# Last image's inverse node degrees sent through DRAM instead of spread by matmul, and its scaled blocks split in three

A Trainium2 kernel in raw Bass, reviewed for correctness before it was run.

## The reference

~~~python
import numpy as np
import jax
import jax.numpy as jnp
def _softmax(x, axis=-1):
    return jax.nn.softmax(x, axis=axis)
def _gelu(x):
    return jax.nn.gelu(x, approximate=True)
def _silu(x):
    return jax.nn.silu(x)
def _sigmoid(x):
    return jax.nn.sigmoid(x)
def _layernorm(x, axis=-1, eps=1e-05):
    m = jnp.mean(x, axis=axis, keepdims=True)
    v = jnp.var(x, axis=axis, keepdims=True)
    return (x - m) / jnp.sqrt(v + eps)
def _scatter_add(tgt, idx, src, axis=0):
    return tgt.at[idx].add(src)
def _segment_sum(src, seg, n):
    return jax.ops.segment_sum(src, seg, n)
kernel_name = 'mk_conv_preact_d1_conv_nchw256_r2_ec796a'
def setup_inputs(seed: int=0):
    np.random.seed(seed)
    _w = jnp.asarray
    def _rec_inputs():
        import jax
        import jax.numpy as jnp
        _gk = jax.random.key(seed)
        x = -0.0002928 + 1 * jax.random.normal(jax.random.fold_in(_gk, 1), (4, 128, 32, 32), jnp.float32)
        return x
    x = _rec_inputs()
    def _L0_conv_setup():
        import jax, jax.numpy as jnp
        import numpy as np
        THRESHOLD = 10.0
        K = 24
        EPS = 1e-09
        BN_EPS = 1e-05
        key = jax.random.key(seed)
        k0, k1, k2, k3 = jax.random.split(key, 4)
        B, C, H, W = (4, 128, 32, 32)
        x = jax.random.normal(k0, (B, C, H, W), jnp.float32)
        fc_w = jax.random.normal(k1, (C, C), jnp.float32) * (1.0 / np.sqrt(C))
        fc_b = jax.random.normal(k2, (C,), jnp.float32) * 0.01
        dist_w = jax.random.normal(k3, (32, C), jnp.float32) * (1.0 / np.sqrt(C))
        bn_gamma = jnp.ones((C,), jnp.float32)
        bn_beta = jnp.zeros((C,), jnp.float32)
        return {'x': x, 'fc_w': fc_w, 'fc_b': fc_b, 'dist_w': dist_w, 'bn_gamma': bn_gamma, 'bn_beta': bn_beta}
    _L0_conv_all = _L0_conv_setup()
    _L0_conv_in = {k: v for k, v in _L0_conv_all.items() if k in ('fc_w', 'fc_b', 'dist_w', 'bn_gamma', 'bn_beta')}
    del _L0_conv_all
    return {'x': x, 'L0_conv_fc_w': _L0_conv_in['fc_w'], 'L0_conv_fc_b': _L0_conv_in['fc_b'], 'L0_conv_dist_w': _L0_conv_in['dist_w'], 'L0_conv_bn_gamma': _L0_conv_in['bn_gamma'], 'L0_conv_bn_beta': _L0_conv_in['bn_beta']}
def reference(x, L0_conv_fc_w, L0_conv_fc_b, L0_conv_dist_w, L0_conv_bn_gamma, L0_conv_bn_beta):
    import jax
    import jax.numpy as jnp
    def _L0_conv_ref(x, fc_w, fc_b, dist_w, bn_gamma, bn_beta):
        import jax, jax.numpy as jnp
        import numpy as np
        THRESHOLD = 10.0
        K = 24
        EPS = 1e-09
        BN_EPS = 1e-05
        B, C, H, W = x.shape
        N = H * W
        x_flat = x.reshape(B, C, N).transpose(0, 2, 1)
        emb = jnp.einsum('bnc,ec->bne', x_flat, dist_w)
        sq = jnp.sum(emb * emb, axis=-1)
        d2 = sq[:, :, None] + sq[:, None, :] - 2.0 * jnp.einsum('bne,bme->bnm', emb, emb)
        dist = jnp.sqrt(jnp.clip(d2, 0.0))
        _, idx = jax.lax.top_k(-dist, K)
        bi = jnp.arange(B)[:, None, None]
        ni = jnp.arange(N)[None, :, None]
        knn_mask = jnp.zeros((B, N, N), bool).at[bi, ni, idx].set(True)
        adj = knn_mask & (dist <= THRESHOLD)
        adj = adj | jnp.eye(N, dtype=bool)[None]
        adj_f = adj.astype(x.dtype)
        X_lin = x_flat @ fc_w.T + fc_b
        Dv = jnp.clip(jnp.sum(adj_f, axis=2), EPS, None)
        De = jnp.clip(jnp.sum(adj_f, axis=1), EPS, None)
        H_De_inv = adj_f / De[:, None, :]
        S = H_De_inv @ adj_f.transpose(0, 2, 1) / Dv[:, :, None]
        out_flat = S @ X_lin + x_flat
        out = out_flat.transpose(0, 2, 1).reshape(B, C, H, W)
        mean = jnp.mean(out, axis=(0, 2, 3))
        var = jnp.var(out, axis=(0, 2, 3))
        o = (out - mean[None, :, None, None]) * jax.lax.rsqrt(var[None, :, None, None] + BN_EPS)
        o = o * bn_gamma[None, :, None, None] + bn_beta[None, :, None, None]
        return o * jax.nn.sigmoid(o)
    def _gn(v, G=32, eps=1e-05):
        B_, C_, H_, W_ = v.shape
        g = v.reshape(B_, G, C_ // G, H_, W_)
        m = jnp.mean(g, axis=(2, 3, 4), keepdims=True)
        s = jnp.var(g, axis=(2, 3, 4), keepdims=True)
        return ((g - m) / jnp.sqrt(s + eps)).reshape(v.shape)
    def _ln_c(v, eps=1e-06):
        m = jnp.mean(v, axis=1, keepdims=True)
        s = jnp.var(v, axis=1, keepdims=True)
        return (v - m) / jnp.sqrt(s + eps)
    def _ln_t(v, eps=1e-05):
        m = jnp.mean(v, axis=-1, keepdims=True)
        s = jnp.var(v, axis=-1, keepdims=True)
        return (v - m) / jnp.sqrt(s + eps)
    def _to_tokens(v):
        B_, C_, H_, W_ = v.shape
        return v.reshape(B_, C_, H_ * W_).transpose(0, 2, 1)
    def _from_tokens(t, like):
        B_, C_, H_, W_ = like.shape
        return t.transpose(0, 2, 1).reshape(B_, C_, H_, W_)
    x = x + _L0_conv_ref(_gn(x), L0_conv_fc_w, L0_conv_fc_b, L0_conv_dist_w, L0_conv_bn_gamma, L0_conv_bn_beta)
    return x
_drawn_inputs = setup_inputs
def setup_inputs(seed=0):
    import zlib
    import numpy as np
    out = dict(_drawn_inputs(seed))
    spreads = {'L0_conv_bn_gamma': (1.0, 0.2), 'L0_conv_bn_beta': (0.0, 0.1)}
    factors = {}
    for name, (base, spread) in spreads.items():
        noise = np.random.default_rng([zlib.crc32(name.encode()), seed]).standard_normal(out[name].shape)
        drawn = base * np.exp(spread * noise) if base else spread * noise
        out[name] = jnp.asarray(drawn.astype(out[name].dtype))
    for name, factor in factors.items():
        out[name] = (out[name] * factor).astype(out[name].dtype)
    return out
~~~

## The kernel before

This version passed the check below.

Parts that the change does not touch are left out, as marked.

~~~python
from contextlib import ExitStack
import concourse.bass as bass
from concourse import mybir
from concourse.alu_op_type import AluOpType as ALU
import numpy as np
ACT = mybir.ActivationFunctionType
AX = mybir.AxisListType
F32 = mybir.dt.float32
BF16 = mybir.dt.bfloat16
F32R = mybir.dt.float32r
I32 = mybir.dt.int32
P = 128
B, C, N, E = 4, 128, 1024, 32
TILES = N // P
ALL = B * TILES
HALF = N // 2
TH = TILES // 2
PIECES = 3
T_PIECES = 2
NEAREST = 24
CHUNK = 64
CHUNKS = N // CHUNK
GROUP = 4
GN_EPS, BN_EPS = 1e-5, 1e-5
assert GN_EPS == BN_EPS
KEYS = 10
HS = TILES
HTS = 5
NEAR = 18
SCALE_AT = {TILES + 5: 0, 2 * TILES + 5: 1, 3 * TILES + 3: 2}
THRS = 8
FLAGS = 3
XBUFS = 3
AHEAD = 4
SCALE_STEPS = {1: 4, 2: 4, 3: 3}
EMB_STEPS = {1: 1, 6: 2, 11: 3}
X_MIDDLE = {0: (0, 0), 1: (0, 1), 5: (1, 0), 6: (1, 1), 10: (2, 0), 13: (2, 1), 20: (3, 0), 21: (3, 1)}
X_LOW = {0: (0, 0), 1: (0, 1), 5: (1, 0), 6: (1, 1), 11: (2, 0), 14: (2, 1), 20: (3, 0), 21: (3, 1)}
WIDEN_STEPS = [{7: (0, 1), 8: (2, 3), 9: (4, 5), 11: (6,), 12: (7,)}] * 2 +\
    [{7: (0, 1), 8: (2, 3), 12: (4, 5, 6, 7)}, {6: (0, 1), 7: (2, 3)}]
X_STEPS = {3: [(1, 0)], 4: [(1, 1)], 8: [(2, 0)], 9: [(2, 1)], 18: [(3, 0), (3, 1)]}
X_DRAINS = {0: [(0, 0), (0, 1)], 4: [(1, 0)], 5: [(1, 1)], 9: [(2, 0)], 10: [(2, 1)], 18: [(3, 0), (3, 1)]}
T_BLOCKS = HALF // (C + 1)
T_BANKS = -(-TILES // T_BLOCKS)
ROWS = E + 2
SECOND = P // 2
TURN = 3 * E
LAST_IN = -float(np.nextafter(np.float32(100), np.float32(200))) / 2
FIRST_OUT = -float(np.nextafter(np.float32(-2 * LAST_IN), np.float32(200))) / 2
UNDER = P - 0.5
UNDER_BITS = int(np.float32(UNDER).view(np.int32))
STEEP = 2.0 ** 80
KEY_SCALE = float(np.nextafter(np.float32(1), np.float32(0))) * STEEP
SELF_NOISE = 2.0 ** -11
SELF_MOST = 49.0
LOWEST = -3.0e38
HIGHEST = -1.0e-20
C_GROUP, C_IDENT, C_SQ, C_LR = 0, P, 2 * P, 3 * P
C_ONE = C_LR + 4
C_END = C_ONE + 1
def constants():
# ... lines 62 to 71 left out
    return c
def halves():
    return [(h, slice(h * HALF, (h + 1) * HALF)) for h in range(2)]
def build(nc, x, fc_wT, fc_b, dist_wide, gamma, beta, const, norm_rows, inv_rows, out):
    ctx = ExitStack()
    with ctx:
        def sb(name, shape, dt=F32):
            return ctx.enter_context(nc.sbuf_tensor(name, shape, dt))
        def ps(name, shape, dt=F32):
            return ctx.enter_context(nc.psum_tensor(name, shape, dt))
        def sem(name):
            return ctx.enter_context(nc.semaphore(name))
# ... lines 84 to 122 left out
        H = sb("H", [P, HS, N], BF16)
        HT = sb("HT", [P, HTS, TILES, P], BF16)
# ... lines 125 to 130 left out
        tp = sb("tp", [P, T_PIECES, N], F32R)
        dvb = sb("dvb", [P, 2, N])
        prod = sb("prod", [P, 2, HALF])
        bn_st = sb("bn_st", [P, B * 2 + 1, 6])
        bn_mv = sb("bn_mv", [P, 2])
        centre = sb("centre", [P, 2])
        bn_s = sb("bn_s", [P, 4])
        pg = ps("pg", [P, 2, HALF])
        pt = ps("pt", [P, T_BANKS, HALF])
        po = ps("po", [P, 2, HALF])
        misc = ps("misc", [P, HALF])
        names = ("const_in d_in w_in x_in0 x_in1 x_in23 out_done setup ones_cols gstat gmean gdm gvar gsd gscale "
                 "xn0_ready xn_ready filled drained po_filled po_drained e_sq n_filled l_made r_made norm_out "
                 "x_hi x_cast x_res x_mid "
                 "x_lo limited signed marked flagged flag_read noise_made key_used h_ready h_used bank_summed t_scaled t_hi "
                 "t_lo widened widened_last gvar_in bn_var rdv_ready turned inv_copied rdv_out dvb_in spread dvb_made o_ready o_used y_ready step slow_step stats_done bn_sd "
                 "bn_affine silu_done summed filler_set").split()
        s = {n: sem("s_" + n) for n in names}
        norm_in = [sem(f"s_norm_in{b}") for b in range(B)]
        ht_in = [sem(f"s_ht_in{i}") for i in range(HTS)]
        def x_cols(b, t, q, wide=C):
            at = q * C + (q > 0)
            return xp[:, b % XBUFS, t, at:at + wide]
        T_GROUPS = [[(0, 3), (3, 1)], [(4, 2), (6, 2)]]
        def flag_at(g, n):
            row = g % FLAGS * (E)
            return misc[row:row + 1, 0:n]
        def least_at(g):
            row = g % FLAGS * (E)
            return least[row:row + 1, 0:1]
        g_sums = [misc, misc, pt[:, 0, :]]
        block = ctx.enter_context(nc.Block())
        first_pairs = [("key", 0, t) for t in range(AHEAD)]
        def pairs_of_step(b, t):
            got = []
            k = b * TILES + t + AHEAD
# ... lines 167 to 170 left out
            return got
        pair = {f: p for p, f in enumerate(first_pairs + [f for b in range(B) for t in range(TILES)
                                                           for f in pairs_of_step(b, t)])}
        po_pair = {("emb", 0): 0, ("x", 0): 1, ("emb", 1): 2, ("x", 1): 3, ("emb", 2): 4, ("x", 2): 5, ("emb", 3): 6}
        def x_bank(b, h):
            return (po if ("x", b) in po_pair else pg)[:, h, :]
        GATHER = {(b, t): (b - 1, 8) for b in range(1, B - 1) for t in (5, 6, 7)}
        GATHER.update({(2, 0): (0, 8), (B - 1, 3): (1, 8)})
        GATHER.update({(B - 1, 4): (B - 2, 12), (B - 1, 5): (B - 2, 12), (B - 1, 6): (B - 2, 8)})
        GROUPS = [(a, a + 1) for a in range(0, ALL - 6, 2)] + [(a,) for a in range(ALL - 6, ALL)]
        LEAD = {g[0]: i for i, g in enumerate(GROUPS)}
        TAIL_OF = {g[-1]: i for i, g in enumerate(GROUPS)}
        RELEASE = {k: [] for k in range(ALL + 1)}
# ... lines 184 to 190 left out
        SCATTER = {k: [] for k in range(ALL)}
# ... lines 192 to 198 left out
        WIDEN = {k: [] for k in range(ALL)}
# ... lines 200 to 208 left out
        FIRST = [(0, HALF // 2), (HALF // 2, HALF), (HALF, N)]
        SILUS = [(b, a, z) for b in range(B) for a, z in (FIRST if b == 0 else parts(b) if b == B - 1 else [(0, N)])]
        SUMS = [(b, a, z) for b in range(B) for a, z in (FIRST if b == 0 else parts(b))]
# ... lines 212 to 214 left out
        def _(sp):
            sp.dma_start(x_sb[:, 0, 0:HALF], x[0, :, 0:HALF]).then_inc(s["x_in0"], 16)
            sp.dma_start(cst[:, :], const).then_inc(s["const_in"], 16)
            sp.wait_ge(s["x_in0"], 32)
            sp.dma_start(x_sb[:, 1, :], x[1]).then_inc(s["x_in1"], 16)
            sp.dma_start(x_sb[:, 2:B, :], x[2:B].rearrange("b c n -> c b n")).then_inc(s["x_in23"], 16)
            def norms_out(b):
                sp.wait_ge(s["r_made"], b + 1)
                sp.dma_start(norm_rows[b, :].rearrange("(h n) -> h n", h=2),
                             right[E:SECOND + E + 1:SECOND, b % 2, :]).then_inc(s["norm_out"], 16)
            def norms_in(b):
                sp.wait_ge(s["norm_out"], 16 * (b + 1))
                sp.dma_start(nsq[:, b, :], norm_rows[b, :].rearrange("(t p) -> p t", p=P),
                             allow_slow_non_contiguous=True).then_inc(norm_in[b], 16)
            def inverse_out(b):
                sp.wait_ge(s["inv_copied"], b + 1)
                sp.dma_start(inv_rows[b, :].rearrange("(t p) -> t p", p=P), inv[TURN:TURN + TILES, b % 2, :])\
                    .then_inc(s["rdv_out"], 16)
            def inverse_in(b):
                if b > 1:
                    sp.wait_ge(s["o_used"], 2 * (b - 1))
                sp.wait_ge(s["rdv_out"], 16 * (b + 1))
                sp.dma_start(dvb[:, b % 2, :], inv_rows[b:b + 1, :].to_broadcast([P, N])).then_inc(s["dvb_in"], 16)
            def transpose(b, t):
                k = b * TILES + t
                if k >= HTS:
                    sp.wait_ge(s["widened"], k - HTS + 1)
                sp.wait_ge(s["h_ready"], k + 1)
                sp.dma_start_transpose(HT[:, k % HTS, :, :], H[:, k % HS, :]).then_inc(ht_in[k % HTS], 16)
            norms_out(0)
            norms_in(0)
            norms_out(1)
            norms_in(1)
            for b in range(B):
                for t in range(TILES):
                    transpose(b, t)
                    if b > 0 and t == 1:
                        inverse_out(b - 1)
                    if b > 0 and t == 3:
                        inverse_in(b - 1)
                    for step, image in EMB_STEPS.items():
                        if image > 1 and b * TILES + t == step - 1:
                            norms_out(image)
                        if image > 1 and b * TILES + t == step:
                            norms_in(image)
            for i, (b, a, z) in enumerate(SUMS):
                sp.wait_ge(s["summed"], i + 1)
                sp.dma_start(out[b, :, a:z], y[:, b, a:z]).then_inc(s["out_done"], 16)
            sp.wait_ge(s["out_done"], 16 * len(SUMS))
        @block.tensor
        def _(pe):
            ident = cst[:, C_IDENT:C_IDENT + P]
            group = cst[:, C_GROUP:C_GROUP + P]
            sqsum = cst[:, C_SQ:C_SQ + P]
            def group_means(k, a, z):
                pe.wait_ge(s["gstat"], k + 1)
                pe.matmul(g_sums[k][:, 0:z - a], group, gn_mv[:, a:z, 0], start=True, stop=True).then_inc(s["gmean"], 1)
            def group_variances(k, a, z):
                pe.wait_ge(s["gdm"], k + 1)
                pe.matmul(g_sums[k][:, B:B + z - a], group, gn_q[:, a:z], start=True, stop=True).then_inc(s["gvar"], 1)
            def bank_free(p, h):
                if p > 0:
                    pe.wait_ge(s["drained"], 2 * (p - 1) + h + 1)
            def po_free(item, h):
                if po_pair[item] > 0:
                    pe.wait_ge(s["po_drained"], 2 * (po_pair[item] - 1) + h + 1)
            def embed(b):
# ... lines 282 to 286 left out
                for h in range(2):
                    po_free(("emb", b), h)
                    for row, half in ((0, h), (SECOND, 1 - h)):
                        rows = slice(row, row + SECOND)
                        mm = pe.matmul(po[rows, h, :], dW[:, rows], xn[:, b, half * HALF:(half + 1) * HALF], start=True,
                                       stop=False, skip_group_check=True)
                    mm.then_inc(s["po_filled"], 1)
            def norms(b):
                pe.wait_ge(s["e_sq"], b + 1)
                for h in range(2):
                    for row, half in ((0, h), (SECOND, 1 - h)):
                        rows = slice(row, row + SECOND)
                        src = slice(half * SECOND, half * SECOND + E)
                        mm = pe.matmul(po[rows, h, :], sqsum[src, rows], esq[src, :], start=False, stop=True,
                                       skip_group_check=True)
                    mm.then_inc(s["n_filled"], 1)
            def fill_x(b, h):
                if b == 0:
# ... lines 305 to 309 left out
                for i in range(TH):
                    n = h * HALF + i * P
                    mm = pe.matmul(x_bank(b, h)[:, i * C:(i + 1) * C], xn[:, b, n:n + P], wT[:, :], start=True, stop=True,
                                   skip_group_check=True)
                mm.then_inc(s["po_filled" if ("x", b) in po_pair else "filled"], 1)
            def fill_key(b, t):
                p = pair["key", b, t]
# ... lines 317 to 319 left out
                for h in range(2):
# ... lines 321 to 323 left out
                    pe.matmul(pg[:, h, :], left[rows, b % 2, at:at + P], right[rows, b % 2, :],
                              start=True, stop=True).then_inc(s["filled"], 1)
            def flag(k):
                if k not in TAIL_OF:
# ... lines 328 to 334 left out
                pe.matmul(flag_at(i, n), one_b[:, :], marks[:, a:a + n], start=True, stop=True,
                          skip_group_check=True).then_inc(s["flagged"], 1)
            def scatter(k):
                b, t = divmod(k, TILES)
                if t == 0:
                    pe.wait_ge(s["x_lo"], 2 * (b + 1))
                    if b == 0:
                        pe.wait_ge(s["ones_cols"], 1)
                        pe.wait_ge(s["gvar_in"], 1)
                    if b > 0:
                        pe.wait_ge(s["t_scaled"], 2 * b)
                pe.wait_ge(s["h_ready"], k + 1)
                for j in range(TILES):
                    lhs = H[:, k % HS, j * P:(j + 1) * P]
                    at = j % T_BLOCKS * (C + 1)
                    for q in range(PIECES):
                        wide = C + 1 if q == 0 else C
                        mm = pe.matmul(pt[:, j // T_BLOCKS, at:at + wide], lhs, x_cols(b, t, q, wide),
                                       start=(t == 0 and j % T_BLOCKS == 0 and q == 0),
                                       stop=(t == TILES - 1 and q == PIECES - 1), skip_group_check=True)
                    if k == ALL - 1 and j == T_BLOCKS - 1:
                        mm.then_inc(s["bank_summed"], 1)
                mm.then_inc(s["h_used"], 1)
            gathered = [0] * B
            def gather(b, n):
                for i in range(gathered[b], gathered[b] + n):
                    part, q, j = i // (T_PIECES * TILES), i // TILES % T_PIECES, i % TILES
                    a, z = parts(b)[part]
                    h = a // HALF
                    if q == 0 and j == 0:
                        if b == 0:
                            pe.wait_ge(s["po_drained"], 2 * po_pair["emb", B - 1] + part + 1)
                        if 0 < b < B - 1:
                            pe.wait_ge(s["o_used"], 2 * (b - 1) + part + 1)
                        pe.wait_ge(s["widened"], min(b * TILES + z // P, ALL - 1))
                        if b == B - 1 and z == N:
                            pe.wait_ge(s["widened_last"], 2)
                    if part == 0 and j % TH == 0:
                        pe.wait_ge(s[("t_hi", "t_lo")[q]], 2 * b + j // TH + 1)
                    mm = pe.matmul(out_bank(b, part), tp[:, q, j * C:(j + 1) * C], wide[:, h, j, a - h * HALF:z - h * HALF],
                                   start=(j == 0 and q == 0), stop=(j == TILES - 1 and q == T_PIECES - 1),
                                   skip_group_check=True)
                    if q == T_PIECES - 1 and j == TILES - 1:
                        mm.then_inc(s["o_ready"], 1)
                gathered[b] += n
            def turn_inverse(b):
                pe.wait_ge(s["rdv_ready"], b + 1)
                if b > 0:
                    pe.wait_ge(s["inv_copied"], b)
                pe.matmul(misc[TURN:TURN + TILES, 2 * TILES:2 * TILES + P], rdv[:, b, :], ident, start=True, stop=True,
                          skip_group_check=True).then_inc(s["turned"], 1)
            def spread_inverse(b):
                pe.wait_ge(s["rdv_ready"], b + 1)
                for h in range(2):
                    pe.wait_ge(s["drained"], 2 * (len(pair) - 1) + h + 1)
                    for i in range(TH):
                        t = h * TH + i
                        mm = pe.matmul(pg[:, h, i * P:(i + 1) * P], rdv[:, b, t:t + 1].to_broadcast([P, P]), ident,
                                       start=True, stop=True, skip_group_check=True)
                    mm.then_inc(s["spread"], 1)
            def keep_busy(n):
                for i in range(n):
                    pe.matmul(pt[:, 1, :], filler[:, 0:P], filler[:, :], start=True, stop=True,
                              skip_group_check=True)
            pe.wait_ge(s["filler_set"], 1)
            keep_busy(12)
            pe.wait_ge(s["const_in"], 16)
            group_means(0, 0, 1)
            keep_busy(2)
            group_variances(0, 0, 1)
            keep_busy(4)
            embed(0)
# ... lines 407 to 418 left out
            for b in range(B):
                for t in range(TILES):
# ... lines 421 to 434 left out
                    if k == 1:
                        group_variances(2, 2, B)
                    if b > 0 and t == SCALE_STEPS[b]:
                        turn_inverse(b - 1)
                    if (b, t) in GATHER:
                        gather(*GATHER[b, t])
                    if k > 0 and not early:
                        flag(k - 1)
                    if k < 4:
                        keep_busy(3)
            flag(ALL - 1)
            scatter(ALL - 3)
            scatter(ALL - 2)
            scatter(ALL - 1)
            spread_inverse(B - 1)
            gather(B - 1, len(parts(B - 1)) * T_PIECES * TILES)
        @block.scalar
        def _(act):
            act.dma_start(x_sb[:, 0, HALF:N], x[0, :, HALF:N]).then_inc(s["x_in0"], 16)
            act.dma_start(dW[:, :], dist_wide).then_inc(s["d_in"], 16)
            act.dma_start(wT[:, :], fc_wT).then_inc(s["w_in"], 16)
            act.dma_start(bias[:, :], fc_b).then_inc(s["w_in"], 16)
            act.dma_start(gb[:, 0:1], gamma).then_inc(s["w_in"], 16)
            act.dma_start(gb[:, 1:2], beta).then_inc(s["w_in"], 16)
            act.wait_ge(s["setup"], 1)
            act.activation(warm[:, :], eps_col[:, :], ACT.Sqrt)
            def group_sd(k, a, z):
# ... lines 462 to 489 left out
            def drain_x(b, h):
# ... lines 491 to 493 left out
                else:
                    act.wait_ge(s["filled"], 2 * pair["x", b, 0] + h + 1)
                if b > 0:
                    act.wait_ge(s["x_lo"], 2 * (b - 1) + h + 1)
                act.activation(x32[:, cols], x_bank(b, h), ACT.Copy).then_inc(s["x_hi"], 1)
                act.wait_ge(s["x_hi"], 2 * b + h + 1)
                act.sem_inc(s["po_drained" if ("x", b) in po_pair else "drained"], 1)
            def drain_key(b, t):
                p = pair["key", b, t]
                k = b * TILES + t
                for h, cols in halves():
                    act.wait_ge(s["filled"], 2 * p + h + 1)
                    if h == 0 and k >= KEYS:
                        act.wait_ge(s["key_used"], k - KEYS + 1)
                    act.activation(key[:, k % KEYS, cols], pg[:, h, :], ACT.Copy).then_inc(s["drained"], 1)
            def adjacency(k):
                b, t = divmod(k, TILES)
# ... lines 511 to 516 left out
            def mark(k):
# ... lines 518 to 520 left out
                b, t = divmod(g[0], TILES)
                at = g[0] % THRS
                act.wait_ge(s["signed"], k + 1)
                if g[0] == 0:
                    act.wait_ge(s["setup"], 5)
                if k >= THRS:
                    act.wait_ge(s["flagged"], [k - THRS in g for g in GROUPS].index(True) + 1)
                act.activation(marks[:, at:at + len(g)], cs[:, b, t:t + len(g)], ACT.Sigmoid, scale=-STEEP,
                               bias=most[:, :]).then_inc(s["marked"], 1)
            def t_high(b):
                if b > 0:
                    act.wait_ge(s["o_ready"], 2 * b)
                for h, cols in halves():
                    act.wait_ge(s["t_scaled"], 2 * b + h + 1)
                    act.activation(tp[:, 0, cols], t32[:, cols], ACT.Copy).then_inc(s["t_hi"], 1)
            def copy_inverse(b):
                if b > 1:
                    act.wait_ge(s["rdv_out"], 16 * (b - 1))
                act.wait_ge(s["turned"], b + 1)
                act.activation(inv[TURN:TURN + TILES, b % 2, :], misc[TURN:TURN + TILES, 2 * TILES:2 * TILES + P], ACT.Copy)\
                    .then_inc(s["inv_copied"], 1)
            def widen_last():
                act.wait_ge(ht_in[(ALL - 1) % HTS], 16 * ((ALL - 1) // HTS + 1))
                act.activation(wide[:, 1, TH:TILES, HALF - P:HALF], HT[:, (ALL - 1) % HTS, TH:TILES, :], ACT.Copy)\
                    .then_inc(s["widened_last"], 1)
            def spread_copy(b):
                for h, cols in halves():
                    act.wait_ge(s["spread"], h + 1)
                    act.activation(dvb[:, b % 2, cols], pg[:, h, :], ACT.Copy).then_inc(s["dvb_made"], 1)
            group_sd(0, 0, 1)
            squares(0)
            first_operands()
            drain_key(0, 0)
            group_sd(1, 1, 2)
            drain_key(0, 1)
            drain_key(0, 2)
            act.activation(warm[:, :], eps_col[:, :], ACT.Sigmoid)
            drain_key(0, 3)
            for b in range(B):
                for t in range(TILES):
                    k = b * TILES + t
                    if k > 0:
                        adjacency(k - 1)
                        mark(k - 1)
                    if b > 0 and t == SCALE_STEPS[b] + 1:
                        t_high(b - 1)
                    if b > 0 and t == SCALE_STEPS[b] + 1:
                        copy_inverse(b - 1)
                    if k + AHEAD < ALL:
                        drain_key((k + AHEAD) // TILES, (k + AHEAD) % TILES)
                    if k - 2 in EMB_STEPS:
                        operands(EMB_STEPS[k - 2], 1)
                    if k in EMB_STEPS:
                        squares(EMB_STEPS[k])
                    if k - 1 in EMB_STEPS:
                        operands(EMB_STEPS[k - 1], 0)
                    for bb, h in X_DRAINS.get(k, []):
                        drain_x(bb, h)
            adjacency(ALL - 1)
            mark(ALL - 1)
            t_high(B - 1)
            widen_last()
            spread_copy(B - 1)
            act.activation(warm[:, :], eps_col[:, :], ACT.Silu)
            act.wait_ge(s["bn_affine"], 2)
            for b, a, z in SILUS:
                act.activation(y[:, b, a:z], y[:, b, a:z], ACT.Silu, scale=bn_s[:, 2:3],
                               bias=bn_s[:, 3:4]).then_inc(s["silu_done"], 1)
        @block.gpsimd
        def _(pool):
            pool.memset(filler[:, :], 1.0).then_inc(s["filler_set"], 1)
            pool.memset(eps_col[:, :], GN_EPS).then_inc(s["setup"], 1)
            pool.memset(minus_half[:, :], -0.5).then_inc(s["setup"], 1)
            pool.memset(one_b[:, :], 1.0).then_inc(s["setup"], 1)
            pool.memset(cwork[:, 1, CHUNKS * 8:CHUNKS * 8 + 8], LAST_IN).then_inc(s["setup"], 1)
# ... lines 596 to 617 left out
            def t_low(b):
                for h, cols in halves():
                    pool.wait_ge(s["t_hi"], 2 * b + h + 1)
                    pool.tensor_tensor(tp[:, 1, cols], t32[:, cols], tp[:, 0, cols].bitcast(F32), ALU.subtract)\
                        .then_inc(s["t_lo"], 1)
            def widen(k):
                b, t = divmod(k, TILES)
                pool.wait_ge(ht_in[k % HTS], 16 * (k // HTS + 1))
                if b > 0 and t % TH == 0:
                    pool.wait_ge(s["o_ready"], 2 * (b - 1) + t // TH + 1)
                pool.tensor_copy(wide[:, t // TH, :, t % TH * P:(t % TH + 1) * P], HT[:, k % HTS, :, :]).then_inc(s["widened"], 1)
            def widen_last():
                pool.wait_ge(ht_in[(ALL - 1) % HTS], 16 * ((ALL - 1) // HTS + 1))
                pool.tensor_copy(wide[:, 1, 0:TH, HALF - P:HALF], HT[:, (ALL - 1) % HTS, 0:TH, :]).then_inc(s["widened_last"], 1)
            def residual(b, h):
                pool.wait_ge(s["o_used"], 2 * b + h + 1)
                pool.tensor_tensor(y[:, b, h * HALF:(h + 1) * HALF], prod[:, h, :], xn[:, b, h * HALF:(h + 1) * HALF],
                                   ALU.add).then_inc(s["y_ready"], 1)
            def group_inverse():
                pool.wait_ge(s["gvar_in"], 1)
                pool.wait_ge(s["setup"], 2)
                pool.tensor_tensor(gn_rs[:, 2:B], gn_sd[:, 2:B], minus_half[:, :], ALU.pow).then_inc(s["gscale"], 1)
# ... lines 640 to 680 left out
            widen_last()
            pool.wait_ge(s["bn_var"], 1)
            pool.tensor_tensor(bn_s[:, 1:2], bn_s[:, 0:1], minus_half[:, 0:1], ALU.pow).then_inc(s["bn_sd"], 1)
        @block.vector
        def _(dve):
            chain = [0]
            def signal(ins):
                chain[0] += 1
                ins.then_inc(s["step"], 1)
                return chain[0]
            def link(ins):
                dve.wait_ge(s["step"], signal(ins))
            def group_stats(a, z):
                for b in range(a, z):
# ... lines 695 to 701 left out
            def group_scale(k, a, z):
                dve.wait_ge(s["gmean"], k + 1)
                moved = signal(dve.tensor_tensor(gn_dm[:, a:z], gn_mv[:, a:z, 0], g_sums[k][:, 0:z - a], ALU.subtract))
                signal(dve.tensor_scalar(gn_nm[:, a:z], g_sums[k][:, 0:z - a], -1.0, None, ALU.mult))
                dve.wait_ge(s["step"], moved)
                for b in range(a, z):
                    ins = dve.scalar_tensor_tensor(gn_q[:, b:b + 1], gn_dm[:, b:b + 1], gn_dm[:, b:b + 1],
# ... lines 709 to 713 left out
            def candidates(k, chunks):
                if 0 in chunks:
                    dve.wait_ge(s["drained"], 2 * pair["key", k // TILES, k % TILES] + (1 if k == 0 else 2))
                for c in chunks:
                    if k == 0 and c == CHUNKS // 2:
                        dve.wait_ge(s["drained"], 2 * pair["key", 0, 0] + 2)
                    ins = dve.max(cand[:, k % 2, c, :], key[:, k % KEYS, c * CHUNK:(c + 1) * CHUNK])
                if CHUNKS - 1 in chunks:
                    signal(ins)
            def search(k):
                def ahead(first, end):
                    if k + 1 < ALL:
                        candidates(k + 1, range(first, end))
                src = cand[:, k % 2, :, :].rearrange("p c e -> p (c e)")
                if k == 0:
                    dve.wait_ge(s["setup"], 4)
                dve.wait_ge(s["step"], chain[0])
                for r in range(2):
                    found = signal(dve.max(top[:, k % THRS, r, :], src))
                    ahead(4 * r, 4 * r + 2)
                    dve.wait_ge(s["step"], found)
                    replaced = signal(dve.match_replace(cwork[:, r, 0:CHUNKS * 8], top[:, k % THRS, r, :], src, 2 * FIRST_OUT))
                    ahead(4 * r + 2, 4 * r + 4)
                    dve.wait_ge(s["step"], replaced)
                    src = cwork[:, r, 0:CHUNKS * 8]
                found = signal(dve.max(top[:, k % THRS, 2, :], cwork[:, 1, :]))
                ahead(8, 10)
                dve.wait_ge(s["step"], found)
                limit(k)
                if k in SCALE_AT:
# ... lines 744 to 775 left out
            def pick(k):
# ... lines 777 to 779 left out
                def then(ins):
                    steps[0] += 1
                    ins.then_inc(s["slow_step"], 1)
                    dve.wait_ge(s["slow_step"], steps[0])
                then(dve.tensor_scalar(keyc, keyc, 0.0, FIRST_OUT, ALU.min, ALU.max))
                src = keyc
# ... lines 786 to 793 left out
                dve.sem_clear(s["slow_step"])
            def inverse_de(first, end):
                for bank in range(first // T_BLOCKS, -(-end // T_BLOCKS)):
                    n = min(T_BLOCKS, TILES - bank * T_BLOCKS)
                    ins = dve.reciprocal(rde[:, bank * T_BLOCKS:bank * T_BLOCKS + n], pt[:, bank, C:n * (C + 1):C + 1])
                link(ins)
            def scale_blocks(j, n):
                blocks = pt[:, j // T_BLOCKS, j % T_BLOCKS * (C + 1):(j % T_BLOCKS + n) * (C + 1)]
                return dve.tensor_tensor(t32[:, j * C:(j + n) * C].rearrange("p (j c) -> p j c", c=C),
                                         blocks.rearrange("p (j c) -> p j c", c=C + 1)[:, :, 0:C],
                                         rde[:, j:j + n].unsqueeze(2).to_broadcast([P, n, C]), ALU.mult)
            def scale_t(b):
                if b > 0:
                    dve.wait_ge(s["t_lo"], 2 * b)
                    dve.wait_ge(s["t_hi"], 2 * b)
                if b == B - 1:
                    dve.wait_ge(s["bank_summed"], 1)
                    inverse_de(0, T_BLOCKS)
                    scale_blocks(*T_GROUPS[0][0])
                dve.wait_ge(s["h_used"], TILES * (b + 1))
                inverse_de(T_BLOCKS if b == B - 1 else 0, TILES)
                for h, groups in enumerate(T_GROUPS):
                    for j, n in groups:
                        if b < B - 1 or j > 0:
                            ins = scale_blocks(j, n)
                    ins.then_inc(s["t_scaled"], 1)
            def split_last_t(b):
                for h, cols in halves():
                    dve.wait_ge(s["t_hi"], 2 * b + h + 1)
                    dve.tensor_tensor(tp[:, 1, cols], t32[:, cols], tp[:, 0, cols].bitcast(F32), ALU.subtract)\
                        .then_inc(s["t_lo"], 1)
            def invert_dv(b):
                dve.reciprocal(rdv[:, b, :], cs[:, b, :]).then_inc(s["rdv_ready"], 1)
            def out_part(b, i):
                a, z = parts(b)[i]
                dve.wait_ge(s["o_ready"], 2 * b + i + 1)
                if b > 0:
                    dve.wait_ge(s["y_ready"], 2 * (b - 1) + a // HALF + 1)
                if b < B - 1:
                    dve.wait_ge(s["dvb_in"], 16 * (b + 1))
                else:
                    dve.wait_ge(s["dvb_made"], a // HALF + 1)
                dve.tensor_tensor(prod[:, a // HALF, a % HALF:a % HALF + z - a],
                                  out_bank(b, i), dvb[:, b % 2, a:z], ALU.mult)\
                    .then_inc(s["o_used"], 1)
            def y_stats(b, h):
                dve.wait_ge(s["y_ready"], 2 * b + h + 1)
                return dve.bn_stats(bn_st[:, 2 * b + h, :], y[:, b, h * HALF:(h + 1) * HALF])
            dve.memset(xp[:, :, :, C:C + 1], 1.0).then_inc(s["ones_cols"], 1)
            dve.wait_ge(s["x_in0"], 32)
            dve.wait_ge(s["step"], group_stats(0, 1))
            group_moments(0, 1)
            group_scale(0, 0, 1)
            group_inverse(0, 0, 1)
            dve.wait_ge(s["gscale"], 1)
            for h, cols in halves():
                dve.tensor_scalar(xn[:, 0, cols], x_sb[:, 0, cols], gn_nm[:, 0:1], gn_rs[:, 0:1], ALU.add, ALU.mult)\
                    .then_inc(s["xn0_ready"], 1)
            dve.wait_ge(s["x_in1"], 16)
            dve.wait_ge(s["step"], group_stats(1, 2))
            group_moments(1, 2)
            dve.wait_ge(s["n_filled"], 1)
# ... lines 856 to 861 left out
            group_inverse(1, 1, 2)
            dve.wait_ge(s["step"], group_stats(3, B))
            group_moments(2, B)
            for b in range(B):
                for t in range(TILES):
# ... lines 867 to 870 left out
                    if k == 2:
                        dve.wait_ge(s["gvar"], 3)
                        dve.tensor_scalar(gn_sd[:, 2:B], g_sums[2][:, B:B + 2], GN_EPS, None, ALU.add).then_inc(s["gvar_in"], 1)
                    for g in RELEASE[k]:
                        release(g)
# ... lines 876 to 892 left out
            for i, (a, z) in enumerate(parts(B - 1)):
                out_part(B - 1, i)
                dve.wait_ge(s["o_used"], 2 * (B - 1) + i + 1)
                link(dve.tensor_tensor(y[:, B - 1, a:z], prod[:, a // HALF, a % HALF:a % HALF + z - a],
                                       xn[:, B - 1, a:z], ALU.add))
                ins = dve.bn_stats(bn_st[:, 2 * (B - 1) + i, :], y[:, B - 1, a:z])
            link(ins)
            dve.bn_aggr(bn_mv[:, :], bn_st[:, :, :]).then_inc(s["stats_done"], 1)
            dve.wait_ge(s["w_in"], 16 * 4)
            dve.wait_ge(s["stats_done"], 1)
            dve.tensor_scalar(bn_s[:, 0:1], bn_mv[:, 1:2], BN_EPS, None, ALU.add).then_inc(s["bn_var"], 1)
            link(dve.tensor_tensor(centre[:, 0:1], bn_mv[:, 0:1], bias[:, :], ALU.add))
            link(dve.tensor_tensor(centre[:, 1:2], bias[:, :], centre[:, 0:1], ALU.subtract))
            link(dve.tensor_tensor(centre[:, 0:1], centre[:, 1:2], gb[:, 0:1], ALU.mult))
            dve.wait_ge(s["bn_sd"], 1)
            dve.tensor_tensor(bn_s[:, 2:3], bn_s[:, 1:2], gb[:, 0:1], ALU.mult).then_inc(s["bn_affine"], 1)
            dve.scalar_tensor_tensor(bn_s[:, 3:4], centre[:, 0:1], bn_s[:, 1:2], gb[:, 1:2], ALU.mult, ALU.add)\
# ... lines 910 to 913 left out
def kernel(x, L0_conv_fc_w, L0_conv_fc_b, L0_conv_dist_w, L0_conv_bn_gamma, L0_conv_bn_beta):
# ... lines 915 to 929 left out
    args = [nc.dram_tensor(k, a.shape, mybir.dt.from_np(a.dtype), kind="ExternalInput").ap()
            for k, a in arrays.items()]
    out = nc.dram_tensor("out", (B, C, N), F32, kind="ExternalOutput").ap()
    norm_rows = nc.dram_tensor("norm_rows", (B, N), F32, kind="Internal").ap()
    inv_rows = nc.dram_tensor("inv_rows", (B, N), F32, kind="Internal").ap()
# ... lines 935 to 938 left out
~~~

## The change

The tail of the kernel is shortened. For the last image the inverse degrees are now turned, copied to `inv`, stored to `inv_rows` and broadcast back into `dvb` by two half-row DMAs, as the earlier images already do with one. This replaces the `spread_inverse` matmuls and the `spread_copy` activations. The last `t_high` also runs over three column groups, so that the first three blocks can be rounded and gathered while the rest are still being scaled.

~~~diff
--- before.py
+++ after.py
@@ -142,16 +142,17 @@
         names = ("const_in d_in w_in x_in0 x_in1 x_in23 out_done setup ones_cols gstat gmean gdm gvar gsd gscale "
                  "xn0_ready xn_ready filled drained po_filled po_drained e_sq n_filled l_made r_made norm_out "
                  "x_hi x_cast x_res x_mid "
                  "x_lo limited signed marked flagged flag_read noise_made key_used h_ready h_used bank_summed t_scaled t_hi "
-                 "t_lo widened widened_last gvar_in bn_var rdv_ready turned inv_copied rdv_out dvb_in spread dvb_made o_ready o_used y_ready step slow_step stats_done bn_sd "
+                 "t_lo widened widened_last gvar_in bn_var rdv_ready turned inv_copied rdv_out dvb_in o_ready o_used y_ready step slow_step stats_done bn_sd "
                  "bn_affine silu_done summed filler_set").split()
         s = {n: sem("s_" + n) for n in names}
         norm_in = [sem(f"s_norm_in{b}") for b in range(B)]
         ht_in = [sem(f"s_ht_in{i}") for i in range(HTS)]
         def x_cols(b, t, q, wide=C):
             at = q * C + (q > 0)
             return xp[:, b % XBUFS, t, at:at + wide]
+        LAST_T = [(0, T_BLOCKS), (T_BLOCKS, TH - T_BLOCKS), (TH, TH)]
         T_GROUPS = [[(0, 3), (3, 1)], [(4, 2), (6, 2)]]
         def flag_at(g, n):
             row = g % FLAGS * (E)
             return misc[row:row + 1, 0:n]
@@ -256,8 +257,14 @@
                         if image > 1 and b * TILES + t == step - 1:
                             norms_out(image)
                         if image > 1 and b * TILES + t == step:
                             norms_in(image)
+            inverse_out(B - 1)
+            sp.wait_ge(s["o_used"], 2 * (B - 2))
+            sp.wait_ge(s["rdv_out"], 16 * B)
+            for h, cols in halves():
+                sp.dma_start(dvb[:, (B - 1) % 2, cols], inv_rows[B - 1:B, cols].to_broadcast([P, HALF]))\
+                    .then_inc(s["dvb_in"], 16)
             for i, (b, a, z) in enumerate(SUMS):
                 sp.wait_ge(s["summed"], i + 1)
                 sp.dma_start(out[b, :, a:z], y[:, b, a:z]).then_inc(s["out_done"], 16)
             sp.wait_ge(s["out_done"], 16 * len(SUMS))
@@ -368,9 +375,12 @@
                             pe.wait_ge(s["o_used"], 2 * (b - 1) + part + 1)
                         pe.wait_ge(s["widened"], min(b * TILES + z // P, ALL - 1))
                         if b == B - 1 and z == N:
                             pe.wait_ge(s["widened_last"], 2)
-                    if part == 0 and j % TH == 0:
+                    if part == 0 and q == 0 and b == B - 1:
+                        if j in [first for first, n in LAST_T]:
+                            pe.wait_ge(s["t_hi"], 2 * b + [first for first, n in LAST_T].index(j) + 1)
+                    elif part == 0 and j % TH == 0:
                         pe.wait_ge(s[("t_hi", "t_lo")[q]], 2 * b + j // TH + 1)
                     mm = pe.matmul(out_bank(b, part), tp[:, q, j * C:(j + 1) * C], wide[:, h, j, a - h * HALF:z - h * HALF],
                                    start=(j == 0 and q == 0), stop=(j == TILES - 1 and q == T_PIECES - 1),
                                    skip_group_check=True)
@@ -382,17 +392,8 @@
                 if b > 0:
                     pe.wait_ge(s["inv_copied"], b)
                 pe.matmul(misc[TURN:TURN + TILES, 2 * TILES:2 * TILES + P], rdv[:, b, :], ident, start=True, stop=True,
                           skip_group_check=True).then_inc(s["turned"], 1)
-            def spread_inverse(b):
-                pe.wait_ge(s["rdv_ready"], b + 1)
-                for h in range(2):
-                    pe.wait_ge(s["drained"], 2 * (len(pair) - 1) + h + 1)
-                    for i in range(TH):
-                        t = h * TH + i
-                        mm = pe.matmul(pg[:, h, i * P:(i + 1) * P], rdv[:, b, t:t + 1].to_broadcast([P, P]), ident,
-                                       start=True, stop=True, skip_group_check=True)
-                    mm.then_inc(s["spread"], 1)
             def keep_busy(n):
                 for i in range(n):
                     pe.matmul(pt[:, 1, :], filler[:, 0:P], filler[:, :], start=True, stop=True,
                               skip_group_check=True)
@@ -444,10 +445,10 @@
                         keep_busy(3)
             flag(ALL - 1)
             scatter(ALL - 3)
             scatter(ALL - 2)
+            turn_inverse(B - 1)
             scatter(ALL - 1)
-            spread_inverse(B - 1)
             gather(B - 1, len(parts(B - 1)) * T_PIECES * TILES)
         @block.scalar
         def _(act):
             act.dma_start(x_sb[:, 0, HALF:N], x[0, :, HALF:N]).then_inc(s["x_in0"], 16)
@@ -529,10 +530,11 @@
                                bias=most[:, :]).then_inc(s["marked"], 1)
             def t_high(b):
                 if b > 0:
                     act.wait_ge(s["o_ready"], 2 * b)
-                for h, cols in halves():
-                    act.wait_ge(s["t_scaled"], 2 * b + h + 1)
+                for i, (j, n) in enumerate(LAST_T if b == B - 1 else [(0, TH), (TH, TH)]):
+                    cols = slice(j * C, (j + n) * C)
+                    act.wait_ge(s["t_scaled"], 2 * b + i + 1)
                     act.activation(tp[:, 0, cols], t32[:, cols], ACT.Copy).then_inc(s["t_hi"], 1)
             def copy_inverse(b):
                 if b > 1:
                     act.wait_ge(s["rdv_out"], 16 * (b - 1))
@@ -542,12 +544,8 @@
             def widen_last():
                 act.wait_ge(ht_in[(ALL - 1) % HTS], 16 * ((ALL - 1) // HTS + 1))
                 act.activation(wide[:, 1, TH:TILES, HALF - P:HALF], HT[:, (ALL - 1) % HTS, TH:TILES, :], ACT.Copy)\
                     .then_inc(s["widened_last"], 1)
-            def spread_copy(b):
-                for h, cols in halves():
-                    act.wait_ge(s["spread"], h + 1)
-                    act.activation(dvb[:, b % 2, cols], pg[:, h, :], ACT.Copy).then_inc(s["dvb_made"], 1)
             group_sd(0, 0, 1)
             squares(0)
             first_operands()
             drain_key(0, 0)
@@ -577,11 +575,11 @@
                     for bb, h in X_DRAINS.get(k, []):
                         drain_x(bb, h)
             adjacency(ALL - 1)
             mark(ALL - 1)
+            copy_inverse(B - 1)
             t_high(B - 1)
             widen_last()
-            spread_copy(B - 1)
             act.activation(warm[:, :], eps_col[:, :], ACT.Silu)
             act.wait_ge(s["bn_affine"], 2)
             for b, a, z in SILUS:
                 act.activation(y[:, b, a:z], y[:, b, a:z], ACT.Silu, scale=bn_s[:, 2:3],
@@ -808,9 +806,9 @@
                     dve.wait_ge(s["t_hi"], 2 * b)
                 if b == B - 1:
                     dve.wait_ge(s["bank_summed"], 1)
                     inverse_de(0, T_BLOCKS)
-                    scale_blocks(*T_GROUPS[0][0])
+                    scale_blocks(*T_GROUPS[0][0]).then_inc(s["t_scaled"], 1)
                 dve.wait_ge(s["h_used"], TILES * (b + 1))
                 inverse_de(T_BLOCKS if b == B - 1 else 0, TILES)
                 for h, groups in enumerate(T_GROUPS):
                     for j, n in groups:
@@ -818,9 +816,9 @@
                             ins = scale_blocks(j, n)
                     ins.then_inc(s["t_scaled"], 1)
             def split_last_t(b):
                 for h, cols in halves():
-                    dve.wait_ge(s["t_hi"], 2 * b + h + 1)
+                    dve.wait_ge(s["t_hi"], 2 * b + h + 2)
                     dve.tensor_tensor(tp[:, 1, cols], t32[:, cols], tp[:, 0, cols].bitcast(F32), ALU.subtract)\
                         .then_inc(s["t_lo"], 1)
             def invert_dv(b):
                 dve.reciprocal(rdv[:, b, :], cs[:, b, :]).then_inc(s["rdv_ready"], 1)
@@ -828,12 +826,9 @@
                 a, z = parts(b)[i]
                 dve.wait_ge(s["o_ready"], 2 * b + i + 1)
                 if b > 0:
                     dve.wait_ge(s["y_ready"], 2 * (b - 1) + a // HALF + 1)
-                if b < B - 1:
-                    dve.wait_ge(s["dvb_in"], 16 * (b + 1))
-                else:
-                    dve.wait_ge(s["dvb_made"], a // HALF + 1)
+                dve.wait_ge(s["dvb_in"], 16 * (b + 1 if b < B - 1 or a < HALF else b + 2))
                 dve.tensor_tensor(prod[:, a // HALF, a % HALF:a % HALF + z - a],
                                   out_bank(b, i), dvb[:, b % 2, a:z], ALU.mult)\
                     .then_inc(s["o_used"], 1)
             def y_stats(b, h):
~~~

## The check

The check is the build for the chip, then a run in the instruction-level simulator with its race detector on. The run must end, and the outputs must be finite and agree with the reference within bounds. The ways it can end:

A. it passes
B. a data race: two accesses to the same memory (SBUF, PSUM or DRAM) that nothing orders, a PSUM bank conflict among them
C. a semaphore race: a wait that different increments can meet, or an increment or clear that is not ordered with a wait and can change what the wait sees
D. deadlock or hang: instructions wait on each other for ever, whether the build finds the cycle, the simulator stops, or the run times out
E. NaN or inf turns up in an output or on the way
F. wrong values: finite, but they differ from the reference by more than the check allows
G. a read of memory that was never written or still holds another tile's data, or an access out of bounds
H. the build refuses the kernel: no space, an operand or instruction that the hardware rules do not allow, or a check of the builder such as low-precision accumulation
I. the chip stops the program with an error

## The review, before the run

**`t_scaled` and `t_hi` (safe).** Images 0 to 2 leave both at 6. `T_BLOCKS` is 512 // 129 = 3, so `LAST_T` is (0,3), (3,1), (4,4).
- DVE increments after blocks 0–2, after block 3 and after blocks 4–7, giving 7, 8, 9. `t_high` waits `2 * b + i + 1`, the same 7, 8, 9.
- In the gather, j = 0, 3, 4 wait for `t_hi` 7, 8, 9.
- `split_last_t` needs blocks 0–3 and then 4–7. Its `2 * b + h + 2` gives 8 and 9, and `t_lo` still ends at 7 and 8.
- `scatter` and `scale_t` of the last image wait for 6, which is unchanged.

**`tp` and `t32` reuse (safe).** `t_high` first waits `o_ready` >= 6, so image 2's gather has finished reading `tp`. `scale_t` waits for `t_lo` and `t_hi` at 6 before rewriting `t32`.

**`misc` and `inv` (safe).**
- `turn_inverse(3)` waits `inv_copied` >= 3. It writes partitions 96–103, while the flag rows sit at 0, 32 and 64, in other quadrants.
- `copy_inverse(3)` waits `rdv_out` >= 32, so `inv[:, 1]` has been stored.

**DRAM round trip and `dvb` slot (safe).** SP waits `rdv_out` >= 64 before reading `inv_rows` back. It waits `o_used` >= 4 before overwriting `dvb[:, 1]`, which image 1 used.

**Deadlock.** PE now waits for `rdv_ready` >= 4 before `scatter(ALL - 1)`. DVE's `scale_t(B - 1)` waits for `bank_summed` from that same scatter. This closes a cycle only if `invert_dv(B - 1)` stands after `scale_t(B - 1)` in the DVE lines not shown. The natural place is right after the last release. ACT's `copy_inverse` before `t_high` adds no further cycle in that case.

**PSUM.** `pg` is no longer written in the tail. The old gather never waited for `dvb_made`, so its output banks cannot have depended on `pg` being copied out.

**`dvb_in` (least trusted).** Images 0 to 2 take it to 48 with one DMA each. SP then issues two DMAs back to back, with no wait between them:

`sp.dma_start(dvb[:, (B - 1) % 2, cols], ...).then_inc(s["dvb_in"], 16)`

Both count on the one semaphore, towards 80. DVE waits between the two totals:

`dve.wait_ge(s["dvb_in"], 16 * (b + 1 if b < B - 1 or a < HALF else b + 2))`

For the first half that is 64, and it is meant to say that columns 0–511 have landed. The sixteen increments above 48 can come from either DMA, or some from each, for example eight and eight. If the second DMA finishes first, the value is 64 while the first half is still stale.

Sharing the SP queue does not help. The Trainium skill's page "DMA: Bandwidth & Descriptors" says completion is not FIFO per issuing engine, and that two DMAs in flight on one semaphore can let an intermediate wait pass early. It asks for one semaphore per slot in flight.

Only the wait for 80 is sound, but `out_part(B - 1, 0)` reads `dvb` after 64.

The rest of the kernel avoids this shape:
- `norm_in` has one semaphore per image and `ht_in` one per slot.
- `x_in1` is separate from `x_in23`.
- `x_in0`, and the visible waits on `w_in` and `out_done`, are for the full total.
- `norm_out` and `rdv_out` have a wait between successive DMAs.

The race detector should report the 64 wait as one that different increments can meet. A semaphore per half, or a first wait for 80, would remove the fault.

**Numerics.** The inverse degrees are the same fp32 values by another route, the one used for images 0–2. Shapes `[P, HALF]` agree on both sides.

Chances: A 17%, B 7%, C 65%, D 7%, E 0.5%, F 1.5%, G 1%, H 1%, I 0%.

Forecast: C

## The result

The version failed with a semaphore race.

~~~text
SemaphoreRace: SP (I-181) increments semaphore 152:s_dvb_in from 48 to 64 and is not ordered after DVE (I-4156)'s wait for it >= 48, which can be met by SP (I-164) (incremented it to 48) and also by this update: on hardware the wait may pass after either.
~~~

## The repair

A later version passed the same check. Against the failing version:

~~~diff
--- before.py
+++ after.py
@@ -141,18 +141,19 @@
         misc = ps("misc", [P, HALF])
         names = ("const_in d_in w_in x_in0 x_in1 x_in23 out_done setup ones_cols gstat gmean gdm gvar gsd gscale "
                  "xn0_ready xn_ready filled drained po_filled po_drained e_sq n_filled l_made r_made norm_out "
                  "x_hi x_cast x_res x_mid "
                  "x_lo limited signed marked flagged flag_read noise_made key_used h_ready h_used bank_summed t_scaled t_hi "
                  "t_lo widened widened_last gvar_in bn_var rdv_ready turned inv_copied rdv_out dvb_in o_ready o_used y_ready step slow_step stats_done bn_sd "
                  "bn_affine silu_done summed filler_set").split()
         s = {n: sem("s_" + n) for n in names}
         norm_in = [sem(f"s_norm_in{b}") for b in range(B)]
+        last_in = [sem(f"s_last_in{h}") for h in range(2)]
         ht_in = [sem(f"s_ht_in{i}") for i in range(HTS)]
         def x_cols(b, t, q, wide=C):
             at = q * C + (q > 0)
             return xp[:, b % XBUFS, t, at:at + wide]
         LAST_T = [(0, T_BLOCKS), (T_BLOCKS, TH - T_BLOCKS), (TH, TH)]
         T_GROUPS = [[(0, 3), (3, 1)], [(4, 2), (6, 2)]]
         def flag_at(g, n):
             row = g % FLAGS * (E)
             return misc[row:row + 1, 0:n]
@@ -257,19 +258,19 @@
                         if image > 1 and b * TILES + t == step - 1:
                             norms_out(image)
                         if image > 1 and b * TILES + t == step:
                             norms_in(image)
             inverse_out(B - 1)
             sp.wait_ge(s["o_used"], 2 * (B - 2))
             sp.wait_ge(s["rdv_out"], 16 * B)
             for h, cols in halves():
                 sp.dma_start(dvb[:, (B - 1) % 2, cols], inv_rows[B - 1:B, cols].to_broadcast([P, HALF]))\
-                    .then_inc(s["dvb_in"], 16)
+                    .then_inc(last_in[h], 16)
             for i, (b, a, z) in enumerate(SUMS):
                 sp.wait_ge(s["summed"], i + 1)
                 sp.dma_start(out[b, :, a:z], y[:, b, a:z]).then_inc(s["out_done"], 16)
             sp.wait_ge(s["out_done"], 16 * len(SUMS))
         @block.tensor
         def _(pe):
             ident = cst[:, C_IDENT:C_IDENT + P]
             group = cst[:, C_GROUP:C_GROUP + P]
             sqsum = cst[:, C_SQ:C_SQ + P]
@@ -821,19 +822,22 @@
                     dve.tensor_tensor(tp[:, 1, cols], t32[:, cols], tp[:, 0, cols].bitcast(F32), ALU.subtract)\
                         .then_inc(s["t_lo"], 1)
             def invert_dv(b):
                 dve.reciprocal(rdv[:, b, :], cs[:, b, :]).then_inc(s["rdv_ready"], 1)
             def out_part(b, i):
                 a, z = parts(b)[i]
                 dve.wait_ge(s["o_ready"], 2 * b + i + 1)
                 if b > 0:
                     dve.wait_ge(s["y_ready"], 2 * (b - 1) + a // HALF + 1)
-                dve.wait_ge(s["dvb_in"], 16 * (b + 1 if b < B - 1 or a < HALF else b + 2))
+                if b < B - 1:
+                    dve.wait_ge(s["dvb_in"], 16 * (b + 1))
+                else:
+                    dve.wait_ge(last_in[a // HALF], 16)
                 dve.tensor_tensor(prod[:, a // HALF, a % HALF:a % HALF + z - a],
                                   out_bank(b, i), dvb[:, b % 2, a:z], ALU.mult)\
                     .then_inc(s["o_used"], 1)
             def y_stats(b, h):
                 dve.wait_ge(s["y_ready"], 2 * b + h + 1)
                 return dve.bn_stats(bn_st[:, 2 * b + h, :], y[:, b, h * HALF:(h + 1) * HALF])
             dve.memset(xp[:, :, :, C:C + 1], 1.0).then_inc(s["ones_cols"], 1)
             dve.wait_ge(s["x_in0"], 32)
             dve.wait_ge(s["step"], group_stats(0, 1))
~~~

## Which parts matter

Each of these was run through the same check:

- only the part of the repair at lines 150 to 150 (from `ht_in = [sem(f"s_ht_in{i}") for i in range(HTS)]`) of the failing version: failed with a semaphore race, as before
- the repair without its part at lines 266 to 266 (from `.then_inc(s["dvb_in"], 16)`) of the failing version: failed with a semaphore race, as before
- the repair without its part at lines 830 to 830 (from `dve.wait_ge(s["dvb_in"], 16 * (b + 1 if b < B - 1 or a < HALF else b +`) of the failing version: deadlocked ("DeadlockException: Deadlock detected! / simulate(): machine quiescent with 17 timeline(s) still parked — deadlock: /   core 0 I-184: parked on SemWait { wait: SyncWait { sync_type: semaphore, id: 162, ant_name: Some("s_summed"), wait_mode: sem_ge_imm, wait_value: Some(1), wait_reg: None }, receive_overhead_ns: 0 }")

## Why

**The message.** `s_dvb_in` receives one DMA for each of images 0, 1 and 2 from `inverse_in`, which takes it to 16, 32 and 48. The change then adds two more DMAs on the same semaphore for the last image:

`for h, cols in halves():` … `.then_inc(s["dvb_in"], 16)`

The first of them is the update "from 48 to 64" that the tool calls I-181.

The flagged wait is ">= 48". In `out_part`, the line `dve.wait_ge(s["dvb_in"], 16 * (b + 1 if b < B - 1 or a < HALF else b + 2))` gives 48 only for b = 2. So I-4156 is one of image 2's two waits, and I-164 is image 2's own DMA, which took the semaphore to 48.

**Why nothing orders them.** Before the two new DMAs, SP waits on `s["o_used"]` for `2 * (B - 2)` = 4, and on `s["rdv_out"]` for 64. The first covers both parts of images 0 and 1, which frees slot 1 of `dvb`, but says nothing about image 2's parts. The second says that the stores to `inv_rows` are complete, not that image 2's load back into `dvb` is. `inverse_out(B - 1)` also waits for `inv_copied` >= 4, which goes back through `turned` and `rdv_ready` to DVE's `invert_dv(B - 1)`; that covers only the DVE waits that stand before that reciprocal. SP never waits for `dvb_in` itself. So increments of image 2's DMA and of the last image's DMA can add up to 48, and DVE's wait may pass on a mixture.

In the version before, `dvb_in` ended at 48, because the last image used `spread` and `dvb_made`. No later update existed to meet that wait.

**A second pair of the same kind.** The two halves are issued back to back, and the last image waits for 64 and then 80. By the same rule the second half's update is not ordered after the wait for 64. The run stopped at the earlier pair, so the tool never reported this one.

**What the runs of parts decide.**
- The `last_in` allocation alone fails as before. It only makes semaphores available.
- Without the line that moves the increments, DVE waits on `last_in`, so no wait for 64 or 80 on `dvb_in` remains. It still fails with a semaphore race as before. The later increments of `dvb_in` are therefore enough for the failure, without the last image's waits.
- Without the changed DVE wait, `dvb_in` stops at 48 and `out_part(B - 1, 0)` waits for 64. Nothing can supply it. In code order SP issues both DMAs and then reaches `sp.wait_ge(s["summed"], i + 1)`, where the message shows it parked for 1. DVE stands at its wait in `out_part`, before the statistics and `bn_affine`, for which ACT waits before the final Silu. This is a starved wait, and no race was reported before it.

**The cure.** Moving the increments to `last_in[h]` removes both pairs. `dvb_in` again ends at 48, and a count of 16 on `last_in[h]` can come only from that half's DMA. The DVE line has to follow so that the new semaphores are waited for. This is a real cure and does not merely silence the check.

The split of `t_scaled` and `t_hi`, `turn_inverse(B - 1)` and `copy_inverse(B - 1)` are not at fault. They are unchanged in the version that passed.

**Not settled.** It is not shown which of image 2's two parts is I-4156. The DVE lines that place it are left out, but the report implies that it stands after `invert_dv(B - 1)`: a wait before that would be ordered before the new DMAs through `rdv_ready`, `turned` and `inv_copied`.

## On a chip

It can do harm. The Trainium skill's page "DMA: Bandwidth & Descriptors" says that two DMAs in flight on one semaphore can let a wait pass before the earlier one has landed. Here DVE could then multiply by stale `dvb` columns and give wrong values, but no chip run is shown, and the long gap between image 2's load and the last image's may make the reported pair rare.

## The review in hindsight

The letter and the semaphore were right. The deciding step was to ask which increments could make up an intermediate total of `dvb_in`, and to compare that with the one-semaphore-per-slot habit of `norm_in` and `ht_in`.

The pair it named was not the one reported. It wrote "The race detector should report the 64 wait", but the tool reported image 2's wait for 48 against the first half's DMA. "Images 0 to 2 take it to 48 with one DMA each" was treated as finished history, without asking whether DVE had already passed its wait for 48 when SP issues the new DMAs.

The wait it cited as making the slot safe raised that question. `o_used` >= 4 covers images 0 and 1 only, so as far as that wait goes image 2's `out_part` may still lie ahead.

The narrower view also led to a weak remedy: "or a first wait for 80, would remove the fault". That leaves both DMAs incrementing `dvb_in` while image 2's wait for 48 is open. The run that kept those increments and dropped the waits for 64 and 80 still raced. Its other remedy, a semaphore per half, is the one that passed.

## What to carry to other kernels

When a change adds increments to a semaphore that already serves earlier trips, check every older wait on it as well as the new ones: each new increment must be ordered after every wait for an earlier total that it could help to meet, or after all the increments that such a wait counts. A wait that frees the buffer slot does not give that order when the slot alternates, because it covers the trip two back and not the last one. Give each DMA that may be in flight its own semaphore, unless every wait on a shared one is for the full total or every later increment is ordered as above, and move the wait together with the increment, since moving only one leaves the race or starves the wait.
